# A change to a kernel

A Trainium2 kernel in raw Bass. Each change is traced through the code before it is run; then its result is given, and at the end why.

## The inputs

From the reference program:

~~~python
kernel_name = 'mk_xattn_ffn_d2_seqx_r4_f7cb9f'
~~~

The reference program's inputs, by name, type and shape:

~~~text
x: float32 [16, 128, 512]
ctx_2048: float32 [16, 128, 512]
mask_BxS2_bk0: bool [16, 128]
L0_xattn_decay: float32 []
L0_xattn_W_in: float32 [512, 512]
L0_xattn_b_in: float32 [512]
L0_xattn_W_out: float32 [512, 512]
L0_xattn_b_out: float32 [512]
L0_xattn_gamma: float32 [512]
L0_xattn_beta: float32 [512]
L0_ffn_w_gate: float32 [2048, 512]
L0_ffn_w_up: float32 [2048, 512]
L0_ffn_w_down: float32 [512, 2048]
L0_ffn_ln_weight: float32 [2048]
L1_ffn_gate_w: float32 [8, 512]
L1_ffn_w_gate: float32 [8, 256, 512]
L1_ffn_w_up: float32 [8, 256, 512]
L1_ffn_w_down: float32 [8, 512, 256]
L1_ffn_sh_gate: float32 [512, 512]
L1_ffn_sh_up: float32 [512, 512]
L1_ffn_sh_down: float32 [512, 512]
L1_ffn_se_gate_w: float32 [1, 512]
~~~

## The kernel

This version passes the check below. Parts that the changes do not touch are left out, as marked.

~~~python
from contextlib import ExitStack
import numpy as np
import concourse.bass as bass
from concourse import mybir
ALU = mybir.AluOpType
ACT = mybir.ActivationFunctionType
AX = mybir.AxisListType
F32 = mybir.dt.float32
BF16 = mybir.dt.bfloat16
F16 = mybir.dt.float16
U8 = mybir.dt.uint8
U32 = mybir.dt.uint32
P = 128
MAGIC = 1.5 * 2.0 ** 23
LN_EPS = 1e-5
# ... lines 16 to 18 left out
WSCALE = 64.0
MASKED = -1e30
def pipelined(eng, body, tiles):
    body(0, 0, True, False, False)
    body(1, 1, True, True, False)
    with eng.Fori(0, (tiles - 2) // 2) as i:
        for j in range(2):
            body(i * 2 + 2 + j, j, True, True, True)
    if tiles % 2:
# ... lines 28 to 33 stand in the diff
    with eng.Fori(0, (tiles - 2) // 2) as i:
        for j in range(2):
            body(i * 2 + 2 + j, j)
    if tiles % 2:
        body(tiles - 1, 0)
def model_kernel(nc, x, ctx_in, ctxT_in, mask, decay, w_inT, b_in, w_outT, b_out, gamma, beta,
                 f_gateT, f_upT, f_downT, ln_weight, routerT, e_gateT, e_upT, e_downT,
                 s_gateT, s_upT, s_downT, se_gateT, out):
    B, S, D = x.shape
    T = B * S // P
    DC = D // P
    I = f_gateT.shape[1]
    IC = I // P
    NE, _, H = e_gateT.shape
    HC = H // P
    NSH = s_gateT.shape[1] // H
    NBLK = 2 * T + NE - 1
    CH = 512
    NCH = I // CH
    RAW = DC * 2 * H + HC * D
    ATT_SCALE = float(D) ** -0.5
    assert S == P and D == CH and T % 2 == 0
    es = ExitStack()
    with es:
        def sb(name, shape, dt):
            return es.enter_context(nc.sbuf_tensor(name, shape, dt))
        def sem(name):
            return es.enter_context(nc.semaphore(name))
        x_sb = sb("x_sb", [P, T, D], F32)
        big = sb("big", [P, 28672], F32)
# ... lines 64 to 66 left out
        reg_c = sb("reg_c", [P, 8192], F32)
        reg_x = sb("reg_x", [P, DC * T * P], BF16)
        pair = sb("pair", [P, 2 * D], F32)
        gamma_b, beta_b = pair[:, 0:D], pair[:, D:2 * D]
        extra = sb("extra", [P, 1296], F32)
# ... lines 72 to 74 left out
        ident = sb("ident", [P, P], F32)
        small = sb("small", [P, 960], F32)
        cols = [0]
        def tiny(n):
            cols[0] += n
            assert cols[0] <= 960
            return small[:, cols[0] - n:cols[0]]
        ctx_sb = reg_a[:].rearrange("p (t d) -> p t d", t=T)
# ... lines 83 to 109 left out
        junk = reg_b[:, 3072:3072 + I // 2].bitcast(BF16)
        abs_part = tiny(3 * DC)
# ... lines 112 to 118 stand in the diff
        tmp16 = tiny(T)
        rstd = tiny(T)
        neg_half = tiny(T)
# ... lines 122 to 129 left out
        rlim = tiny(2)
        rrec = tiny(2)
# ... lines 132 to 144 stand in the diff
        ve1 = tiny(2)
        rs1 = tiny(2)
        nmax = tiny(2)
# ... lines 148 to 160 stand in the diff
        rt_raw = extra[:, 1152:1152 + DC * (NE + 1)].rearrange("p (c e) -> p c e", c=DC)
        rt_hi = extra[:, 1190:1208].bitcast(F16).rearrange("p (c e) -> p c e", c=DC)
        rt_lo = extra[:, 1208:1226].bitcast(F16).rearrange("p (c e) -> p c e", c=DC)
        TE = T * NE
        routed_h = extra[:, 1228:1228 + TE // 2].bitcast(BF16)
        cmp_row = extra[0:1, 0:NBLK * NE].rearrange("p (n e) -> p n e", n=NBLK)
        def routing(n):
            return extra[:, TE * n:TE * (n + 1)].rearrange("p (t e) -> p t e", t=T)
        logit, first, second, cand, scr, iota8 = [routing(n) for n in range(6)]
        carry, before = routing(6), routing(7)
        m1, m2, least1, least2, w1, w2, sgate = [tiny(T) for _ in range(7)]
        e_pair = tiny(2 * T).rearrange("p (k t) -> p k t", k=2)
# ... lines 173 to 181 left out
        expert_f = xq[:, 0, 4 * NBLK:6 * NBLK].bitcast(F32)
        tokens_of = tiny(NBLK).bitcast(U32)
        expert_of = tiny(NBLK).bitcast(U32)
        token_now = tiny(2).bitcast(U32)
        GT = CH // P
        NG = T // GT
        sg_s = pair[:].rearrange("p (s n) -> p s n", s=2)
        hT_s = [v.bitcast(F16).rearrange("p (k c n) -> p k c n", k=2, c=HC) for v in (tail, last_x)]
        xg = extra[:, 0:1024].bitcast(F16).rearrange("p (s n) -> p s n", s=2)
        xgT = tail.bitcast(F16).rearrange("p (s n) -> p s n", s=2)
        sg_r = pair[:, 0:2 * H].rearrange("p (s n) -> p s n", s=2)
# ... lines 193 to 199 stand in the diff
        x_landed = sem("x_landed")
        rows_landed = sem("rows_landed")
# ... lines 202 to 204 left out
        raw_landed = [sem(f"raw{i}_landed") for i in range(3)]
# ... lines 206 to 247 left out
        mask_landed = sem("mask_landed")
        ctx2_landed = sem("ctx2_landed")
        dve_c = sem("dve_c")
        ve_done = sem("ve_done")
        rs_done = sem("rs_done")
        xh_done = sem("xh_done")
        xh_tr = sem("xh_tr")
        xhT_done = sem("xhT_done")
        score_mm = sem("score_mm")
        nmax_done = sem("nmax_done")
        prob_done = sem("prob_done")
        prob_tr = sem("prob_tr")
        probT_done = sem("probT_done")
        read_mm = sem("read_mm")
        x3_done = sem("x3_done")
        rt_landed = sem("rt_landed")
        rt_done = sem("rt_done")
        iota_done = sem("iota_done")
        dve_d = sem("dve_d")
        vd_done = sem("vd_done")
        rd_done = sem("rd_done")
        xn_done = sem("xn_done")
        xn_tr = sem("xn_tr")
        xnT_done = sem("xnT_done")
        logit_mm = sem("logit_mm")
# ... lines 273 to 279 stand in the diff
        hot_done = sem("hot_done")
        rank_mm = sem("rank_mm")
# ... lines 282 to 286 left out
        experts_known = sem("experts_known")
# ... lines 288 to 295 left out
        xg_tr = sem("xg_tr")
        xgT_hi = sem("xgT_hi")
        xgT_lo = sem("xgT_lo")
        hr_hi = sem("hr_hi")
        hr_lo = sem("hr_lo")
        hT_done = sem("hT_done")
# ... lines 302 to 305 left out
        w_hi_done = sem("w_hi_done")
        w_lo_done = sem("w_lo_done")
        gu_mm = sem("gu_mm")
        silu_d = sem("silu_d")
        hd_done = sem("hd_done")
        hd_tr = sem("hd_tr")
        dn_mm = sem("dn_mm")
        acc_done = sem("acc_done")
# ... lines 314 to 319 stand in the diff
        table = nc.dram_tensor("token_table", [P * NBLK, 1], U32).ap()
        y_dram = nc.dram_tensor("expert_rows", [NBLK * P, D], F32).ap()
# ... lines 322 to 324 left out
        ctxT_v = ctxT_in.rearrange("b (c p) m -> p c b m", p=P)
# ... lines 326 to 330 left out
        flat_raw = [reg_b, reg_c, reg_a]
        def alone(eng):
# ... lines 333 to 343 stand in the diff
        def _(sp):
            for v, r in ((b_in, b_in_row), (b_out, b_out_row)):
                sp.dma_start(r, v.rearrange("(a n) -> a n", a=1)).then_inc(rows_landed, 16)
            sp.dma_start(decay_row, decay).then_inc(rows_landed, 16)
            sp.dma_start(ctx_sb, ctx_v).then_inc(ctx_landed, 16)
# ... lines 349 to 351 left out
            sp.dma_start(w_in_sb, w_inT.rearrange("(c p) e -> p c e", p=P)).then_inc(win_landed, 16)
            sp.dma_start(w_out_sb, w_outT.rearrange("(c p) e -> p c e", p=P)).then_inc(win_landed, 16)
            for v, r in ((gamma, gamma_b), (beta, beta_b)):
                sp.dma_start(r[:], v.partition_broadcast(P)).then_inc(vec_landed, 16)
            sp.dma_start(raw_sb[0], raw_v[0]).then_inc(raw_landed[0], 16)
            sp.dma_start(raw_sb[1], raw_v[1]).then_inc(raw_landed[1], 16)
            sp.wait_ge(cbar_mm, 1)
            sp.dma_start(raw_sb[2], raw_v[2]).then_inc(raw_landed[2], 16)
# ... lines 360 to 405 stand in the diff
            by_pairs(sp, store_rows, NBLK)
            for g in range(NG):
                sp.wait_ge(acc_done, T + (g + 1) * GT)
                sp.dma_start(out_v[:, g * GT:(g + 1) * GT, :], x_sb[:, g * GT:(g + 1) * GT, :]).then_inc(stored, 16)
            sp.wait_ge(stored, 16 * NG)
        @block.gpsimd
        def _(pool):
            pool.memset(ident[:], 0.0).then_inc(consts_ready, 1)
# ... lines 414 to 435 left out
            with pool.Fori(0, T // 2) as i:
                for j in range(2):
# ... lines 438 to 444 left out
                    alone(pool)
                    pool.tensor_scalar(ms[:, j:j + 1], sumsq[:, j:j + 1], 1.0 / I, RMS_EPS, ALU.mult, ALU.add)\
                        .then_inc(ms_done, 1)
# ... lines 448 to 458 stand in the diff
            pool.iota(iota_n, pattern=[[1, NBLK]], base=0, channel_multiplier=0,
# ... lines 460 to 463 left out
            pool.memset(ones_h, 1.0).then_inc(iota_done, 1)
# ... lines 465 to 475 stand in the diff
                for t in range(T):
                    pool.indirect_dma_start(table, bass.IndirectOffsetOnAxis(place_u[:, a, t:t + 1], 0),
                                            token_id[:, t:t + 1], None).then_inc(table_written, 16)
            pool.wait_ge(table_landed, 16)
            pool.wait_ge(experts_known, 1)
            for j in range(2):
                pool.wait_ge(xn_stored[j], T // 2 * 16)
# ... lines 483 to 503 left out
        def _(act):
# ... lines 505 to 527 left out
            def ffn(t, j, now, back1, back2):
# ... lines 529 to 541 left out
                if back1:
                    act.wait_ge(s_h_done, t)
                    act.activation(hl_buf[:, 1 - j, :], hl_buf[:, 1 - j, :], ACT.Copy, bias=MAGIC,
                                   scale=s_h[:, 1 - j:2 - j]).then_inc(hs_done, 1)
                silu(3)
                if now:
                    act.wait_ge(h_done, t * NCH + NCH + 2)
# ... lines 549 to 585 stand in the diff
            act.activation(e_pair, e_pair, ACT.Exp).then_inc(eexp_done, 1)
            def shared(v):
                for g in range(NG):
                    for c in range(HC):
                        m = (v * NG + g) * HC + c
# ... lines 591 to 593 left out
                        act.activation(sg_s[:, m % 2, :], bank[m % 2], ACT.Silu, scale=1.0 / WSCALE).then_inc(s_silu, 1)
# ... lines 595 to 601 left out
            for j in range(2):
                act.wait_ge(xn_stored[j], T // 2 * 16)
            shared(0)
            act.sem_inc(y_ready, 2)
            def routed(t, j, now, back1, back2):
                b = 1 - j
                if isinstance(t, int) and t == 1:
                    act.wait_ge(s_down_mm, T)
                    for n in range((NE + 1) * NPC, (NE + 2) * NPC):
                        split_high(n)
# ... lines 612 to 622 stand in the diff
                        act.wait_ge(y_stored[j], slot_count(t - 2))
                    act.activation(y_out[:, j, :], bank[4 + j], ACT.Copy).then_inc(y_ready, 1)
            pipelined(act, routed, NBLK)
# ... lines 626 to 629 left out
        def _(pe):
# ... lines 631 to 674 left out
            def ffn(t, j, now, back1, back2):
# ... lines 676 to 688 left out
                if back2:
                    pe.wait_ge(hq_done, t + 1)
                    for half, sem_h in ((0, hqT_a), (1, hqT_b)):
                        for c in range(IC // 2):
                            k = half * IC // 2 + c
                            last = pe.transpose(bank[4 + half].bitcast(BF16)[:, c * P:(c + 1) * P],
# ... lines 695 to 697 left out
                if back2:
# ... lines 699 to 702 left out
                    for k in range(IC):
                        last = pe.matmul(bank[6 + j], hqT[:, k, :], wq_down[:, k, :],
                                         start=(k == 0), stop=(k == IC - 1))
                    last.then_inc(down_mm, 1)
# ... lines 707 to 753 stand in the diff
            def shared_down(v, g, dn):
                for k in range(GT):
                    n = (v * NG + g) * GT + k
                    if n >= 2:
                        pe.wait_ge(acc_done, n - 1)
                    if k == 0:
                        pe.wait_ge(s_hi, (v * NG + g + 1) * HC)
                        pe.wait_ge(s_lo, (v * NG + g + 1) * HC)
                    i = 0
                    for part, ww in ((0, 0), (0, 1), (1, 0)):
                        for c in range(HC):
                            last = pe.matmul(bank[4 + n % 2], hT_s[g % 2][:, part, c, k * P:(k + 1) * P],
                                             dn[ww][:, c, :], start=(i == 0), stop=(i == 3 * HC - 1))
# ... lines 767 to 773 stand in the diff
                        m = (v * NG + g) * HC + c
                        if m >= 2:
                            pe.wait_ge(s_hid, m - 1)
                        for x_or_y, at, done in ((0, 0, s_gate_mm), (2, H, s_up_mm)):
                            i = 0
                            for part, ww in ((0, 0), (0, 1), (1, 0)):
                                for k in range(DC):
                                    last = pe.matmul(bank[x_or_y + m % 2],
# ... lines 782 to 789 left out
            def weights_of(e):
                w = w_all[:, e, :] if isinstance(e, int) else w_all[:, bass.ds(e, 1), :].rearrange("p a w -> p (a w)")
                gu = [w[:, p * RAW:p * RAW + DC * 2 * H].rearrange("p (c i) -> p c i", c=DC) for p in range(2)]
                dn = [w[:, p * RAW + DC * 2 * H:(p + 1) * RAW].rearrange("p (c o) -> p c o", c=HC) for p in range(2)]
                return gu, dn
            pe.wait_ge(xnT_done, T)
            shared(0)
            pe.wait_ge(w_lo_done, (NE + 1) * NPC)
            pe.wait_ge(experts_known, 1)
            pe.wait_ge(acc_done, T)
# ... lines 800 to 808 stand in the diff
                        pe.wait_ge(hd_done, t - 2)
                    n = 0
                    for part, ww in ((0, 0), (0, 1), (1, 0)):
                        if part == 1:
                            pe.wait_ge(xgT_lo, t)
                        for c in range(DC):
                            at = (part * DC + c) * P
                            last = pe.matmul(bank[b], xgT[:, b, at:at + P], gu[ww][:, c, :],
# ... lines 817 to 853 left out
        def _(dve):
            dve.sem_inc(h_done, 2)
            dve.sem_inc(hq_done, 2)
            def tile(buf, t):
                return buf[:, bass.ds(t, 1), :].rearrange("p a d -> p (a d)")
# ... lines 859 to 984 left out
            def ffn(t, j, now, back1, back2):
# ... lines 986 to 1017 left out
                if back1:
                    dve.wait_ge(hs_done, t)
                    dve.tensor_scalar(hq, hl_buf[:, b, :], MAGIC, None, ALU.subtract).then_inc(hq_done, 1)
                if back2:
                    dve.wait_ge(down_mm, t - 1)
# ... lines 1023 to 1089 stand in the diff
            n = 2 * T
            dve.wait_ge(logit_done, 2 * T)
            dve.wait_ge(iota_done, 1)
            def wide(v):
                return v.unsqueeze(2).to_broadcast([P, T, NE])
            def step(ins):
                ins.then_inc(dve_d, 1)
# ... lines 1097 to 1170 left out
            dve.wait_ge(dve_d, n + 5)
            step(dve.scalar_tensor_tensor(place, place, 1.0 - NBLK * P, slot, ALU.mult, ALU.add))
            dve.wait_ge(dve_d, n + 6)
            dve.tensor_copy(place_u, place).then_inc(place_done, 1)
            n += 6
            step(dve.tensor_tensor(cmp_row, iota_n[0:1, :].unsqueeze(2).to_broadcast([1, NBLK, NE]),
                                   ends[0:1, :].unsqueeze(1).to_broadcast([1, NBLK, NE]), ALU.is_ge))
# ... lines 1178 to 1184 stand in the diff
                    t = g * GT + k
                    m = v * T + t
# ... lines 1187 to 1189 left out
                    dve.scalar_tensor_tensor(x_sb[:, t, :], bank[4 + m % 2], sgate[:, t:t + 1], x_sb[:, t, :],
                                             ALU.mult, ALU.add).then_inc(acc_done, 1)
            def routed_sum(t):
                for a, w in ((0, w1), (1, w2)):
                    i = 2 * t + a
                    dve.wait_ge(ya_landed[i % (2 * NPC)], 16 * (i // (2 * NPC) + 1))
                    if a:
                        dve.wait_ge(ya_used, i)
                    dve.scalar_tensor_tensor(x_sb[:, t, :], ya[:, i % (2 * NPC), :], w[:, t:t + 1], x_sb[:, t, :],
                                             ALU.mult, ALU.add).then_inc(ya_used, 1)
            def shared(v):
# ... lines 1201 to 1206 stand in the diff
                                                 ALU.mult, ALU.mult).then_inc(s_hid, 1)
                        dve.wait_ge(s_hi, m + 1)
                        dve.tensor_tensor(hT_s[g % 2][:, 1, c, :], sg_s[:, m % 2, :], hT_s[g % 2][:, 0, c, :],
                                          ALU.subtract).then_inc(s_lo, 1)
                        if v == 0:
                            for k in range(NPC):
# ... lines 1213 to 1221 stand in the diff
                b = 1 - j
# ... lines 1223 to 1242 stand in the diff
           L0_xattn_gamma, L0_xattn_beta, L0_ffn_w_gate, L0_ffn_w_up, L0_ffn_w_down, L0_ffn_ln_weight, L1_ffn_gate_w,
           L1_ffn_w_gate, L1_ffn_w_up, L1_ffn_w_down, L1_ffn_sh_gate, L1_ffn_sh_up, L1_ffn_sh_down, L1_ffn_se_gate_w):
# ... lines 1245 to 1269 left out
~~~

## The check

Each version is built for the chip and then run in the instruction-level simulator with its race detector on. The run must end, and the outputs must be finite and agree with the reference within bounds. A version can fail by a data race, a semaphore race, a deadlock, NaN or inf, wrong values, a read of memory that it has not written, or a refusal by the build. The simulator fills memory that was never written with NaN and refuses most reads of bytes that still belong to an earlier tile.

## Change 1, to the kernel above

~~~diff
--- before.py
+++ after.py
@@ -28,6 +28,15 @@
         body(tiles - 1, 0, True, True, True)
     body(tiles, tiles % 2, False, True, True)
     body(tiles + 1, (tiles + 1) % 2, False, False, True)
+def staged(eng, body, tiles, depth):
+    head = depth + depth % 2
+    for n in range(head):
+        body(n, n % 2, lambda k: n - k >= 0)
+    with eng.Fori(0, (tiles - head) // 2) as i:
+        for j in range(2):
+            body(i * 2 + (head + j), j, lambda k: True)
+    for n in range(tiles, tiles + depth):
+        body(n, n % 2, lambda k: n - k < tiles)
 def by_pairs(eng, body, tiles):
     body(0, 0)
     body(1, 1)
@@ -112,7 +121,8 @@
         wabs = tiny(3)
         wmean = tiny(3)
         wscale = tiny(3)
-        stats = tiny(6 * T).rearrange("p (t s) -> p t s", s=6)
+        stats_flat = tiny(6 * T)
+        stats = stats_flat.rearrange("p (t s) -> p t s", s=6)
         mean2 = tiny(T)
         mean = tiny(T)
         vpe = tiny(T)
@@ -132,13 +142,14 @@
         s_h = tiny(2)
         dq_h = tiny(2)
         ctxT_sb = reg_b[:].rearrange("p (c n) -> p c n", c=DC)
-        mask_sb = reg_x[:, 0:T * P // 2].bitcast(U8)
-        negb = reg_x[:, 1024:1024 + 2 * T * P].bitcast(F32).rearrange("p (t m) -> p t m", t=T)
+        mask_sb = extra[:, 0:T * P // 4].bitcast(U8)
+        negb = reg_x[:, 0:2 * T * P].bitcast(F32).rearrange("p (t m) -> p t m", t=T)
         xh = pair[:].rearrange("p (s d) -> p s d", s=2)
-        xhT = reg_c[:, 1024:2048].rearrange("p (s d) -> p s d", s=2)
-        smx = reg_c[:, 2048:2304].rearrange("p (s d) -> p s d", s=2)
-        prob = reg_c[:, 2304:2560].rearrange("p (s d) -> p s d", s=2)
-        probT = reg_c[:, 2560:2816].rearrange("p (s d) -> p s d", s=2)
+        xhT = big[:, 0:1024].rearrange("p (s d) -> p s d", s=2)
+        xn = big[:, 1024:2048].rearrange("p (s d) -> p s d", s=2)
+        smx = big[:, 2048:2304].rearrange("p (s d) -> p s d", s=2)
+        prob = big[:, 2304:2560].rearrange("p (s d) -> p s d", s=2)
+        probT = big[:, 2560:2816].rearrange("p (s d) -> p s d", s=2)
         valid = tiny(T)
         st1 = tiny(12).rearrange("p (s k) -> p s k", s=2)
         mv = tiny(4).rearrange("p (s k) -> p s k", s=2)
@@ -148,13 +159,17 @@
         rsum = tiny(2)
         rv = tiny(2)
         rv2 = tiny(2)
+        st2 = stats_flat[:, 0:12].rearrange("p (s k) -> p s k", s=2)
+        mv2 = stats_flat[:, 12:16].rearrange("p (s k) -> p s k", s=2)
+        ve2 = stats_flat[:, 16:18]
+        rs2 = stats_flat[:, 18:20]
         xnT = reg_c[:].bitcast(F16).rearrange("p (c n) -> p c n", c=2 * DC)
         tail = big[:, 9 * RAW:9 * RAW + 1024]
-        xhl = tail.bitcast(F16).rearrange("p (s n) -> p s n", s=2)
         RS = 1024
         NPC = RAW // RS
-        stage = reg_x[:, 0:2 * NPC * RS].bitcast(F32).rearrange("p (s w) -> p s w", s=NPC)
+        stage = reg_x[:, 0:2 * RAW].bitcast(F32)
         last_x = reg_x[:, 2 * NPC * RS:2 * NPC * RS + 2048].bitcast(F32)
+        xhl = last_x.bitcast(F16).rearrange("p (s n) -> p s n", s=2)
         w_all = big[:, 0:(NE + 1) * RAW].bitcast(F16).rearrange("p (e w) -> p e w", e=NE + 1)
         lower_h = extra[:, 1024:1024 + P // 2].bitcast(BF16)
         ones_h = extra[:, 1088:1088 + P // 2].bitcast(BF16)
@@ -193,7 +208,7 @@
         h_hl = pair[:, 2 * H:4 * H].bitcast(F16).rearrange("p (s n) -> p s n", s=2)
         hT_r = xq
         y_out = last_x.rearrange("p (s n) -> p s n", s=2)
-        ya = stage[:].rearrange("p s w -> p (s w)").rearrange("p (s n) -> p s n", n=D)
+        ya = stage.rearrange("p (s n) -> p s n", n=D)
         psum = es.enter_context(nc.psum_tensor("psum", [P, 8 * CH], F32))
         bank = [psum[:, i * CH:(i + 1) * CH] for i in range(8)]
         consts_ready = sem("consts_ready")
@@ -273,7 +288,8 @@
         edif_done = sem("edif_done")
         eexp_done = sem("eexp_done")
         weights_done = sem("weights_done")
-        w_landed = [sem(f"w{i}_landed") for i in range(NPC)]
+        w_landed = [sem(f"w{i}_landed") for i in range(NE + 2)]
+        ctxT_landed = [sem(f"ctxT{i}_landed") for i in range(4)]
         xhl_hi_done = sem("xhl_hi_done")
         xhl_done = sem("xhl_done")
         xn_stored = [sem(f"xn{i}_stored") for i in range(2)]
@@ -314,6 +330,7 @@
         stored = sem("stored")
         lnw_landed = sem("lnw_landed")
         smx_done = sem("smx_done")
+        mask_done = sem("mask_done")
         rv_done = sem("rv_done")
         logit_done = sem("logit_done")
         xn_dram = nc.dram_tensor("xn_rows", [T * P, 2 * D], F16).ap()
@@ -333,11 +350,14 @@
             eng.nop(nofuse=True)
         def slot_count(t):
             return (t // 2) * 16
+        def raw_unit(u):
+            return big[:, (u + 1) * RAW:(u + 2) * RAW] if u < NE else stage
         def piece_of(n, part):
             u, k = divmod(n, NPC)
-            e = u - 1 if 1 <= u <= NE else NE
             at = part * RAW + k * RS
-            return w_all[:, e, at:at + RS]
+            return w_all[:, u % (NE + 1), at:at + RS]
+        def raw_piece_of(n):
+            return raw_unit(n // NPC)[:, n % NPC * RS:(n % NPC + 1) * RS]
         def raw_piece(m, c):
             return flat_raw[m][:, c * 4 * CH:(c + 1) * 4 * CH]
         @block.sync
@@ -360,46 +380,42 @@
             sp.wait_ge(wq_done, 3)
             sp.dma_start(lnw_b, ln_weight.partition_broadcast(P)).then_inc(lnw_landed, 16)
             sp.dma_start(ctx_sb, ctx_v).then_inc(ctx2_landed, 16)
+            sp.dma_start(mask_sb, mask.partition_broadcast(P)).then_inc(mask_landed, 16)
             sp.wait_ge(x2_done, T)
-            for c in range(DC):
-                sp.dma_start(ctxT_sb[:, c, :].rearrange("p (b m) -> p b m", b=T), ctxT_v[:, c]).then_inc(ctx2_landed, 16)
-            sp.dma_start(mask_sb, mask.partition_broadcast(P)).then_inc(mask_landed, 16)
+            for q in range(4):
+                for c in range(DC):
+                    sp.dma_start(ctxT_sb[:, c, :].rearrange("p (b m) -> p b m", b=T)[:, q * T // 4:(q + 1) * T // 4, :],
+                                 ctxT_v[:, c, q * T // 4:(q + 1) * T // 4, :]).then_inc(ctxT_landed[q], 16)
             with nc.allow_non_contiguous_dma(reason="router columns are narrow"):
                 sp.dma_start(rt_raw[:, :, 0:NE], routerT.rearrange("(c p) e -> p c e", p=P)).then_inc(rt_landed, 16)
                 sp.dma_start(rt_raw[:, :, NE:NE + 1], se_gateT.rearrange("(c p) e -> p c e", p=P)).then_inc(rt_landed, 16)
             sp.wait_ge(iota_done, 3)
             sp.dma_start(table.rearrange("(p n) a -> p (n a)", n=NBLK), zeros).then_inc(table_cleared, 16)
-            def load_weights(n):
-                u, k = divmod(n, NPC)
-                s = n % NPC
-                if n >= NPC:
-                    sp.wait_ge(w_lo_done, n - NPC + 1)
+            def load_weights(u):
                 if 1 <= u <= NE:
                     gate_w, up_w, down_w = e_gateT[u - 1], e_upT[u - 1], e_downT[u - 1]
                 else:
                     v = u // NE
                     gate_w, up_w, down_w = [s_gateT[:, v * H:(v + 1) * H], s_upT[:, v * H:(v + 1) * H],
                                             s_downT[v * H:(v + 1) * H, :]]
-                if k < NPC - 1:
-                    pieces = stage[:, s, :].rearrange("p (c g i) -> p c g i", c=2, g=2)
-                    for g, w in ((0, gate_w), (1, up_w)):
-                        sp.dma_start(pieces[:, :, g, :], w[k * 2 * P:(k + 1) * 2 * P, :]
-                                     .rearrange("(c p) i -> p c i", p=P)).then_inc(w_landed[s], 16)
-                else:
-                    sp.dma_start(stage[:, s, :].rearrange("p (c o) -> p c o", c=HC),
-                                 down_w.rearrange("(c p) o -> p c o", p=P)).then_inc(w_landed[s], 32)
-            sp.wait_ge(x3_done, T)
-            for n in range(NPC):
-                load_weights(n)
+                raw = raw_unit(u)
+                gu = raw[:, 0:DC * 2 * H].rearrange("p (c g i) -> p c g i", c=DC, g=2)
+                for g, w in ((0, gate_w), (1, up_w)):
+                    sp.dma_start(gu[:, :, g, :], w.rearrange("(c p) i -> p c i", p=P)).then_inc(w_landed[u], 16)
+                sp.dma_start(raw[:, DC * 2 * H:].rearrange("p (c o) -> p c o", c=HC),
+                             down_w.rearrange("(c p) o -> p c o", p=P)).then_inc(w_landed[u], 16)
+            for u in range(3):
+                load_weights(u)
             for t in range(T):
                 sp.wait_ge(xhl_done, t + 1)
                 sp.dma_start(xn_dram[t * P:(t + 1) * P, :], xhl[:, t % 2, :]).then_inc(xn_stored[t % 2], 16)
-            for n in range(NPC, (NE + 1) * NPC):
-                load_weights(n)
+            sp.wait_ge(x3_done, T)
+            for u in range(3, NE + 1):
+                load_weights(u)
             sp.wait_ge(table_written, 2 * T * 16)
             sp.dma_start(tokens_of, table.rearrange("(p n) a -> p (n a)", n=NBLK)).then_inc(table_landed, 16)
-            for n in range((NE + 1) * NPC, (NE + 2) * NPC):
-                load_weights(n)
+            sp.wait_ge(w_lo_done, (NE + 1) * NPC)
+            load_weights(NE + 1)
             def store_rows(n, j):
                 sp.wait_ge(y_ready, n + 3)
                 sp.dma_start(y_dram[bass.ds(n * P, P), :], y_out[:, j, :]).then_inc(y_stored[j], 16)
@@ -448,11 +464,6 @@
                     pool.wait_ge(ms_done, t + 1)
                     pool.tensor_tensor(rinv[:, j:j + 1], ms[:, j:j + 1], neg_half[:, 0:1], ALU.pow)\
                         .then_inc(rinv_done, 1)
-            with pool.Fori(0, T // 2) as i:
-                for j in range(2):
-                    pool.wait_ge(ve_done, i * 2 + j + 1)
-                    pool.tensor_tensor(rs1[:, j:j + 1], ve1[:, j:j + 1], neg_half[:, 0:1], ALU.pow)\
-                        .then_inc(rs_done, 1)
             pool.wait_ge(x2_done, T)
             pool.iota(iota8, pattern=[[0, T], [1, NE]], base=0, channel_multiplier=0,
                       allow_small_or_imprecise_dtypes=True).then_inc(iota_done, 1)
@@ -465,11 +476,17 @@
             pool.wait_ge(iota_done, 6)
             pool.affine_select(out=lower_h, in_=lower_h, compare_op=ALU.is_gt, fill=0.0, base=0,
                                pattern=[[1, P]], channel_multiplier=-1).then_inc(iota_done, 1)
-            with pool.Fori(0, T // 2) as i:
-                for j in range(2):
-                    pool.wait_ge(vd_done, i * 2 + j + 1)
-                    pool.tensor_tensor(rs1[:, j:j + 1], ve1[:, j:j + 1], neg_half[:, 0:1], ALU.pow)\
-                        .then_inc(rd_done, 1)
+            def attend(n, j, on):
+                if on(0):
+                    pool.wait_ge(ve_done, n + 1)
+                    pool.tensor_tensor(rs1[:, j:j + 1], ve1[:, j:j + 1], neg_half[:, 0:1], ALU.pow).then_inc(rs_done, 1)
+                b = 1 - j
+                if on(3):
+                    pool.wait_ge(vd_done, n - 2)
+                    pool.tensor_tensor(rs2[:, b:b + 1], ve2[:, b:b + 1], neg_half[:, 0:1], ALU.pow).then_inc(rd_done, 1)
+                    pool.wait_ge(xhl_hi_done, n - 2)
+                    pool.tensor_tensor(xhl[:, b, D:2 * D], xn[:, b, :], xhl[:, b, 0:D], ALU.subtract).then_inc(xhl_done, 1)
+            staged(pool, attend, T, 5)
             pool.wait_ge(table_cleared, 16)
             pool.wait_ge(place_done, 1)
             for a in range(2):
@@ -549,37 +566,39 @@
                     act.activation(junk, h_buf[:, j, :], ACT.Square,
                                    accum_out=sumsq[:, j:j + 1]).then_inc(sq_done, 1)
             pipelined(act, ffn, T)
-            def attend(t, j, now, back1, back2):
-                if now:
-                    act.wait_ge(xh_tr, t + 1)
-                    act.activation(xhT[:, j, :], bank[j], ACT.Copy).then_inc(xhT_done, 1)
-                if back1:
-                    act.wait_ge(nmax_done, t)
-                    act.activation(prob[:, 1 - j, :], smx[:, 1 - j, :], ACT.Exp, bias=nmax[:, 1 - j:2 - j],
-                                   accum_out=rsum[:, 1 - j:2 - j]).then_inc(prob_done, 1)
-                    act.wait_ge(prob_tr, t)
-                    act.activation(probT[:, 1 - j, :], bank[5 - j][:, 0:P], ACT.Copy).then_inc(probT_done, 1)
-            pipelined(act, attend, T)
             act.wait_ge(rt_landed, 32)
             act.activation(rt_hi, rt_raw, ACT.Copy, scale=WSCALE).then_inc(rt_done, 1)
-            def route(t, j, now, back1, back2):
+            def attend(n, j, on):
                 b = 1 - j
-                if now:
-                    act.wait_ge(xn_done, t + 1)
-                    if not isinstance(t, int) or t >= 2:
-                        act.wait_ge(xn_tr, t - 1)
-                        act.wait_ge(xn_stored[j], slot_count(t))
-                    act.activation(xhl[:, j, 0:D], xh[:, j, :], ACT.Copy).then_inc(xhl_hi_done, 1)
-                if back1:
-                    act.wait_ge(xn_tr, t)
+                if on(1):
+                    act.wait_ge(xh_tr, n)
+                    act.activation(xhT[:, b, :], bank[7 * b], ACT.Copy).then_inc(xhT_done, 1)
+                if on(2):
+                    act.wait_ge(prob_tr, n - 1)
+                    act.activation(probT[:, j, :], bank[2][:, 0:P], ACT.Copy).then_inc(probT_done, 1)
+                if on(4):
+                    act.wait_ge(xn_tr, n - 3)
                     alone(act)
-                    act.activation(xnT[:, :, bass.ds((t - 1) * P, P)],
-                                   bank[b].bitcast(F16).rearrange("p (c n) -> p c n", c=2 * DC),
+                    act.activation(xnT[:, :, bass.ds((n - 4) * P, P)],
+                                   bank[5].bitcast(F16).rearrange("p (c n) -> p c n", c=2 * DC),
                                    ACT.Copy).then_inc(xnT_done, 1)
-            pipelined(act, route, T)
+                if on(3):
+                    act.wait_ge(xn_done, n - 2)
+                    if not isinstance(n, int) or n - 3 >= 2:
+                        act.wait_ge(xn_tr, n - 4)
+                        act.wait_ge(xn_stored[b], (n - 3) // 2 * 16)
+                    act.activation(xhl[:, b, 0:D], xn[:, b, :], ACT.Copy).then_inc(xhl_hi_done, 1)
+                if on(1):
+                    act.wait_ge(nmax_done, n)
+                    act.activation(prob[:, b, :], smx[:, b, :], ACT.Exp, bias=nmax[:, b:b + 1],
+                                   accum_out=rsum[:, b:b + 1]).then_inc(prob_done, 1)
+            staged(act, attend, T, 5)
             def split_high(n):
-                act.wait_ge(w_landed[n % NPC], 32 * (n // NPC + 1))
-                act.activation(piece_of(n, 0), stage[:, n % NPC, :], ACT.Copy, scale=WSCALE).then_inc(w_hi_done, 1)
+                if n % NPC == 0:
+                    act.wait_ge(w_landed[n // NPC], 48)
+                    if n >= NPC:
+                        act.wait_ge(w_lo_done, n)
+                act.activation(piece_of(n, 0), raw_piece_of(n), ACT.Copy, scale=WSCALE).then_inc(w_hi_done, 1)
             for n in range(NPC):
                 split_high(n)
             act.wait_ge(edif_done, 1)
@@ -612,11 +631,12 @@
                 if back1:
                     act.wait_ge(gu_mm, t)
                     act.activation(sg_r[:, b, :], bank[b][:, 0:H], ACT.Silu, scale=1.0 / WSCALE).then_inc(silu_d, 1)
-                    act.wait_ge(hd_done, t)
-                    act.activation(h_hl[:, b, 0:H], sg_r[:, b, :], ACT.Copy).then_inc(hr_hi, 1)
                 if now:
                     act.wait_ge(xg_tr, t + 1)
                     act.activation(xgT[:, j, 0:D], bank[2].bitcast(F16)[:, 0:D], ACT.Copy).then_inc(xgT_hi, 1)
+                if back1:
+                    act.wait_ge(hd_done, t)
+                    act.activation(h_hl[:, b, 0:H], sg_r[:, b, :], ACT.Copy).then_inc(hr_hi, 1)
                 if back2:
                     act.wait_ge(dn_mm, t - 1)
                     if not isinstance(t, int) or t >= 4:
@@ -707,47 +727,50 @@
                 gate_up(2)
                 gate_up(3)
             pipelined(pe, ffn, T)
-            def attend(t, j, now, back1, back2):
-                if now:
-                    if isinstance(t, int) and t == 0:
-                        pe.wait_ge(ctx2_landed, 16 * (DC + 1))
-                    pe.wait_ge(xh_done, t + 1)
+            pe.wait_ge(rt_done, 2)
+            pe.wait_ge(ctx2_landed, 16)
+            pe.wait_ge(ctxT_landed[0], 16 * DC)
+            def attend(n, j, on):
+                b = 1 - j
+                if on(1):
+                    pe.wait_ge(xh_done, n)
                     for c in range(DC):
-                        last = pe.transpose(bank[j][:, c * P:(c + 1) * P], xh[:, j, c * P:(c + 1) * P], ident[:])
+                        last = pe.transpose(bank[7 * b][:, c * P:(c + 1) * P], xh[:, b, c * P:(c + 1) * P], ident[:])
                     last.then_inc(xh_tr, 1)
-                    pe.wait_ge(xhT_done, t + 1)
-                    for c in range(DC):
-                        last = pe.matmul(bank[2 + j][:, 0:P], xhT[:, j, c * P:(c + 1) * P],
-                                         ctxT_sb[:, c, bass.ds(t * P, P)], start=(c == 0), stop=(c == DC - 1))
-                    last.then_inc(score_mm, 1)
-                if back1:
-                    pe.wait_ge(prob_done, t)
-                    pe.transpose(bank[5 - j][:, 0:P], prob[:, 1 - j, :], ident[:]).then_inc(prob_tr, 1)
-                    pe.wait_ge(probT_done, t)
-                    pe.matmul(bank[7 - j], probT[:, 1 - j, :], ctx_sb[:, bass.ds(t - 1, 1), :]
-                              .rearrange("p a d -> p (a d)"), start=True, stop=True).then_inc(read_mm, 1)
-            pipelined(pe, attend, T)
-            pe.wait_ge(rt_done, 2)
-            def route(t, j, now, back1, back2):
-                if now:
-                    pe.wait_ge(xhl_hi_done, t + 1)
-                    pe.wait_ge(xhl_done, t + 1)
-                    if not isinstance(t, int) or t >= 2:
-                        pe.wait_ge(xnT_done, t - 1)
+                if on(2):
+                    pe.wait_ge(prob_done, n - 1)
+                    pe.transpose(bank[2][:, 0:P], prob[:, j, :], ident[:]).then_inc(prob_tr, 1)
+                if on(4):
+                    pe.wait_ge(xhl_done, n - 3)
                     for c in range(2 * DC):
-                        last = pe.transpose(bank[j].bitcast(F16)[:, c * P:(c + 1) * P],
+                        last = pe.transpose(bank[5].bitcast(F16)[:, c * P:(c + 1) * P],
                                             xhl[:, j, c * P:(c + 1) * P], ident16[:])
                     last.then_inc(xn_tr, 1)
-                if back1:
-                    pe.wait_ge(xnT_done, t)
-                    n = 0
+                if on(1):
+                    if isinstance(n, int) and n == T // 4 + 1:
+                        for q in range(1, 4):
+                            pe.wait_ge(ctxT_landed[q], 16 * DC)
+                    pe.wait_ge(xhT_done, n)
+                    for c in range(DC):
+                        last = pe.matmul(bank[1][:, 0:P], xhT[:, b, c * P:(c + 1) * P],
+                                         ctxT_sb[:, c, bass.ds((n - 1) * P, P)], start=(c == 0), stop=(c == DC - 1))
+                    last.then_inc(score_mm, 1)
+                if on(5):
+                    pe.wait_ge(xnT_done, n - 4)
+                    if not isinstance(n, int) or n > 5:
+                        pe.wait_ge(logit_done, n * 2 - 10)
+                    i = 0
                     for part, ww in ((0, rt_hi), (0, rt_lo), (1, rt_hi)):
                         for c in range(DC):
-                            last = pe.matmul(bank[3 - j][:, 0:NE + 1], xnT[:, part * DC + c, bass.ds((t - 1) * P, P)],
-                                             ww[:, c, :], start=(n == 0), stop=(n == 3 * DC - 1))
-                            n += 1
+                            last = pe.matmul(bank[6][:, 0:NE + 1], xnT[:, part * DC + c, bass.ds((n - 5) * P, P)],
+                                             ww[:, c, :], start=(i == 0), stop=(i == 3 * DC - 1))
+                            i += 1
                     last.then_inc(logit_mm, 1)
-            pipelined(pe, route, T)
+                if on(2):
+                    pe.wait_ge(probT_done, n - 1)
+                    pe.matmul(bank[3 + j], probT[:, j, :], ctx_sb[:, bass.ds(n - 2, 1), :]
+                              .rearrange("p a d -> p (a d)"), start=True, stop=True).then_inc(read_mm, 1)
+            staged(pe, attend, T, 5)
             pe.wait_ge(hot_done, 1)
             pe.matmul(bank[6][:, 0:TE], lower_h, routed_h, start=True, stop=True)
             pe.matmul(bank[7][:, 0:TE], ones_h, routed_h, start=True, stop=True).then_inc(rank_mm, 1)
@@ -767,7 +790,7 @@
                             i += 1
                     last.then_inc(s_down_mm, 1)
             def shared(v):
-                gu, dn = weights_of(NE)
+                gu, dn = weights_of(0)
                 pe.wait_ge(w_lo_done, NPC if v == 0 else (NE + 2) * NPC)
                 for g in range(NG):
                     for c in range(HC):
@@ -800,9 +823,9 @@
             def routed(t, j, now, back1, back2):
                 b = 1 - j
                 if back1:
-                    gu, _ = weights_of(pe.value_load(expert_of[0:1, bass.ds(t - 1, 1)], min_val=0, max_val=NE - 1))
+                    gu, _ = weights_of(pe.value_load(expert_of[0:1, bass.ds(t - 1, 1)], min_val=1, max_val=NE))
                 if back2:
-                    _, dn = weights_of(pe.value_load(expert_of[0:1, bass.ds(t - 2, 1)], min_val=0, max_val=NE - 1))
+                    _, dn = weights_of(pe.value_load(expert_of[0:1, bass.ds(t - 2, 1)], min_val=1, max_val=NE))
                 if back1:
                     pe.wait_ge(xgT_hi, t)
                     if not isinstance(t, int) or t >= 3:
@@ -1023,67 +1046,66 @@
                     dve.scalar_tensor_tensor(tile(x_sb, t - 2), bank[6 + j], dq_h[:, j:j + 1], tile(x_sb, t - 2),
                                              ALU.mult, ALU.add).then_inc(x2_done, 1)
             pipelined(dve, ffn, T)
-            dve.wait_ge(mask_landed, 16)
-            dve.tensor_reduce(valid, mask_sb.rearrange("p (t m) -> p t m", t=T), AX.X, ALU.max).then_inc(dve_c, 1)
-            dve.tensor_scalar(negb.rearrange("p t m -> p (t m)"), mask_sb, -1.0, -MASKED, ALU.add, ALU.mult)\
-               .then_inc(dve_c, 1)
-            dve.wait_ge(dve_c, 2)
             dve.wait_ge(x2_done, T)
-            def norm_start(t, j, k, chain, out_sem):
-                dve.bn_stats(st1[:, j, :], tile(x_sb, t)).then_inc(chain, 1)
+            def norm_start(t, st, mv, ve, chain, k, out_sem):
+                dve.bn_stats(st, tile(x_sb, t)).then_inc(chain, 1)
                 dve.wait_ge(chain, k + 1)
                 alone(dve)
-                dve.bn_aggr(mv[:, j, :], st1[:, j, :]).then_inc(chain, 1)
+                dve.bn_aggr(mv, st).then_inc(chain, 1)
                 dve.wait_ge(chain, k + 2)
-                dve.tensor_scalar(ve1[:, j:j + 1], mv[:, j, 1:2], LN_EPS, None, ALU.add).then_inc(out_sem, 1)
-            def attend(t, j, now, back1, back2):
+                dve.tensor_scalar(ve, mv[:, 1:2], LN_EPS, None, ALU.add).then_inc(out_sem, 1)
+            def attend(n, j, on):
                 b = 1 - j
-                if now:
-                    norm_start(t, j, t * 2 + 2, dve_c, ve_done)
-                if back1:
-                    dve.wait_ge(score_mm, t)
-                    dve.scalar_tensor_tensor(smx[:, b, :], bank[3 - j][:, 0:P], ATT_SCALE, tile(negb, t - 1),
+                if on(0):
+                    norm_start(n, st1[:, j, :], mv[:, j, :], ve1[:, j:j + 1], dve_c, n * 2, ve_done)
+                if on(3):
+                    dve.wait_ge(x3_done, n - 2)
+                    alone(dve)
+                    norm_start(n - 3, st2[:, b, :], mv2[:, b, :], ve2[:, b:b + 1], dve_d, (n - 3) * 2, vd_done)
+                if isinstance(n, int) and n == 0:
+                    dve.wait_ge(mask_landed, 16)
+                    dve.tensor_reduce(valid, mask_sb.rearrange("p (t m) -> p t m", t=T), AX.X, ALU.max)\
+                       .then_inc(mask_done, 1)
+                    dve.tensor_scalar(negb.rearrange("p t m -> p (t m)"), mask_sb, -1.0, -MASKED, ALU.add, ALU.mult)\
+                       .then_inc(mask_done, 1)
+                    dve.wait_ge(rt_done, 1)
+                    dve.scalar_tensor_tensor(rt_lo, rt_raw, WSCALE, rt_hi, ALU.mult, ALU.subtract).then_inc(rt_done, 1)
+                    dve.wait_ge(mask_done, 2)
+                if on(1):
+                    dve.wait_ge(score_mm, n)
+                    dve.scalar_tensor_tensor(smx[:, b, :], bank[1][:, 0:P], ATT_SCALE, tile(negb, n - 1),
                                              ALU.mult, ALU.add).then_inc(smx_done, 1)
-                    dve.wait_ge(smx_done, t)
+                    dve.wait_ge(smx_done, n)
                     dve.tensor_reduce(nmax[:, b:b + 1], smx[:, b, :], AX.X, ALU.max, negate=True)\
                        .then_inc(nmax_done, 1)
-                if back2:
-                    dve.wait_ge(read_mm, t - 1)
+                if on(3):
+                    dve.wait_ge(rd_done, n - 2)
+                    dve.tensor_scalar(xn[:, b, :], tile(x_sb, n - 3), mv2[:, b, 0:1], rs2[:, b:b + 1],
+                                      ALU.subtract, ALU.mult).then_inc(xn_done, 1)
+                if on(0):
+                    dve.wait_ge(rs_done, n + 1)
+                    dve.tensor_scalar(xh[:, j, :], tile(x_sb, n), mv[:, j, 0:1], rs1[:, j:j + 1],
+                                      ALU.subtract, ALU.mult).then_inc(xh_done, 1)
+                if on(2):
                     dve.reciprocal(rv[:, j:j + 1], rsum[:, j:j + 1]).then_inc(rv_done, 1)
-                    dve.wait_ge(rv_done, (t - 2) * 2 + 1)
-                    dve.tensor_tensor(rv2[:, j:j + 1], rv[:, j:j + 1], valid[:, bass.ds(t - 2, 1)], ALU.mult)\
+                if on(5):
+                    dve.wait_ge(logit_mm, n - 4)
+                    dve.tensor_scalar(tile(logit, n - 5), bank[6][:, 0:NE], 1.0 / WSCALE, None, ALU.mult)\
+                       .then_inc(logit_done, 1)
+                    dve.tensor_scalar(e_pair[:, 1, bass.ds(n - 5, 1)], bank[6][:, NE:NE + 1], -1.0 / WSCALE,
+                                      None, ALU.mult).then_inc(logit_done, 1)
+                if on(2):
+                    dve.wait_ge(rv_done, n * 2 - 3)
+                    dve.tensor_tensor(rv2[:, j:j + 1], rv[:, j:j + 1], valid[:, bass.ds(n - 2, 1)], ALU.mult)\
                        .then_inc(rv_done, 1)
-                    dve.wait_ge(rv_done, (t - 2) * 2 + 2)
-                    dve.scalar_tensor_tensor(tile(x_sb, t - 2), bank[6 + j], rv2[:, j:j + 1], tile(x_sb, t - 2),
+                    dve.wait_ge(rv_done, n * 2 - 2)
+                    dve.wait_ge(read_mm, n - 1)
+                    dve.scalar_tensor_tensor(tile(x_sb, n - 2), bank[3 + j], rv2[:, j:j + 1], tile(x_sb, n - 2),
                                              ALU.mult, ALU.add).then_inc(x3_done, 1)
-                if now:
-                    dve.wait_ge(rs_done, t + 1)
-                    dve.tensor_scalar(xh[:, j, :], tile(x_sb, t), mv[:, j, 0:1], rs1[:, j:j + 1],
-                                      ALU.subtract, ALU.mult).then_inc(xh_done, 1)
-            pipelined(dve, attend, T)
-            dve.wait_ge(x3_done, T)
-            dve.wait_ge(rt_done, 1)
-            dve.scalar_tensor_tensor(rt_lo, rt_raw, WSCALE, rt_hi, ALU.mult, ALU.subtract).then_inc(rt_done, 1)
-            def route(t, j, now, back1, back2):
-                if now:
-                    norm_start(t, j, t * 2, dve_d, vd_done)
-                    dve.wait_ge(rd_done, t + 1)
-                    dve.tensor_scalar(xh[:, j, :], tile(x_sb, t), mv[:, j, 0:1], rs1[:, j:j + 1],
-                                      ALU.subtract, ALU.mult).then_inc(xn_done, 1)
-                if back2:
-                    dve.wait_ge(logit_mm, t - 1)
-                    dve.tensor_scalar(tile(logit, t - 2), bank[2 + j][:, 0:NE], 1.0 / WSCALE, None, ALU.mult)\
-                       .then_inc(logit_done, 1)
-                    dve.tensor_scalar(e_pair[:, 1, bass.ds(t - 2, 1)], bank[2 + j][:, NE:NE + 1], -1.0 / WSCALE,
-                                      None, ALU.mult).then_inc(logit_done, 1)
-                if now:
-                    dve.wait_ge(xhl_hi_done, t + 1)
-                    dve.tensor_tensor(xhl[:, j, D:2 * D], xh[:, j, :], xhl[:, j, 0:D], ALU.subtract)\
-                       .then_inc(xhl_done, 1)
-            pipelined(dve, route, T)
+            staged(dve, attend, T, 5)
             def split_low(n):
                 dve.wait_ge(w_hi_done, n + 1)
-                dve.scalar_tensor_tensor(piece_of(n, 1), stage[:, n % NPC, :], WSCALE, piece_of(n, 0),
+                dve.scalar_tensor_tensor(piece_of(n, 1), raw_piece_of(n), WSCALE, piece_of(n, 0),
                                          ALU.mult, ALU.subtract).then_inc(w_lo_done, 1)
             for n in range(NPC):
                 split_low(n)
@@ -1178,7 +1200,7 @@
             dve.wait_ge(dve_d, n + 1)
             step(dve.reduce_sum(expert_f[0:1, :], cmp_row, AX.X))
             dve.wait_ge(dve_d, n + 2)
-            dve.tensor_scalar(expert_of[0:1, :], expert_f[0:1, :], float(NE - 1), None, ALU.min).then_inc(experts_known, 1)
+            dve.tensor_scalar(expert_of[0:1, :], expert_f[0:1, :], float(NE - 1), 1.0, ALU.min, ALU.add).then_inc(experts_known, 1)
             n += 2
             def shared_sum(v, g):
                 for k in range(GT):
@@ -1201,6 +1223,9 @@
                 for g in range(NG):
                     for c in range(HC):
                         m = (v * NG + g) * HC + c
+                        if v and m > NG * HC:
+                            for k in range(2):
+                                routed_sum((m - NG * HC - 1) * 2 + k)
                         dve.wait_ge(s_up_mm, m + 1)
                         dve.wait_ge(s_silu, m + 1)
                         dve.scalar_tensor_tensor(sg_s[:, m % 2, :], bank[2 + m % 2], 1.0 / WSCALE, sg_s[:, m % 2, :],
@@ -1213,9 +1238,9 @@
                                 split_low(NPC + (g * HC + c) * NPC + k)
                         if c == 0 and g:
                             shared_sum(v, g - 1)
-                    if v:
-                        for k in range(GT):
-                            routed_sum(g * GT + k)
+                if v:
+                    routed_sum(T - 2)
+                    routed_sum(T - 1)
                 shared_sum(v, NG - 1)
             shared(0)
             def routed(t, j, now, back1, back2):
@@ -1223,20 +1248,21 @@
                 if isinstance(t, int) and t == 1:
                     for m in range((NE + 1) * NPC, (NE + 2) * NPC):
                         split_low(m)
+                if back2:
+                    dve.wait_ge(hd_tr, t - 1)
+                    dve.tensor_copy(hT_r[:].bitcast(F16)[:, j, :], bank[6 + j].bitcast(F16)[:, 0:2 * H])\
+                       .then_inc(hT_done, 1)
                 if back1:
                     dve.wait_ge(silu_d, t)
                     dve.scalar_tensor_tensor(sg_r[:, b, :], bank[b][:, H:2 * H], 1.0 / WSCALE, sg_r[:, b, :],
                                              ALU.mult, ALU.mult).then_inc(hd_done, 1)
+                if now:
+                    dve.wait_ge(xg_tr, t + 1)
+                    dve.tensor_copy(xgT[:, j, D:2 * D], bank[3].bitcast(F16)[:, 0:D]).then_inc(xgT_lo, 1)
+                if back1:
                     dve.wait_ge(hr_hi, t)
                     dve.tensor_tensor(h_hl[:, b, H:2 * H], sg_r[:, b, :], h_hl[:, b, 0:H], ALU.subtract)\
                        .then_inc(hr_lo, 1)
-                if now:
-                    dve.wait_ge(xg_tr, t + 1)
-                    dve.tensor_copy(xgT[:, j, D:2 * D], bank[3].bitcast(F16)[:, 0:D]).then_inc(xgT_lo, 1)
-                if back2:
-                    dve.wait_ge(hd_tr, t - 1)
-                    dve.tensor_copy(hT_r[:].bitcast(F16)[:, j, :], bank[6 + j].bitcast(F16)[:, 0:2 * H])\
-                       .then_inc(hT_done, 1)
             pipelined(dve, routed, NBLK)
             shared(1)
 def kernel(x, ctx_2048, mask_BxS2_bk0, L0_xattn_decay, L0_xattn_W_in, L0_xattn_b_in, L0_xattn_W_out, L0_xattn_b_out,
~~~

### Trace

1. Hunks in order.
- `staged` is added: a software pipeline with `depth` 5.
- `stats_flat` is exposed, and `st2`, `mv2`, `ve2`, `rs2` become views in its first 20 columns.
- `mask_sb` moves to `extra`, `negb` to `reg_x` from 0, `xhT/xn/smx/prob/probT` to `big[0:2816]`, and `xhl` to `last_x`. `stage` is now flat, and `ya` is a view taken directly from it.
- Semaphores: `w_landed` becomes one per unit, and `ctxT_landed[4]` and `mask_done` are new.
- `raw_unit`, `piece_of` and `raw_piece_of` set new weight slots.
- SP: earlier mask load, ctxT in quarters, whole-unit weight loads.
- Pool, ACT, PE and DVE: the two loops `attend` and `route` merge into one `staged` attend on banks 0 to 7.
- `weights_of(0)` serves the shared expert, and `expert_of` is shifted by one.
- `routed_sum` is interleaved, and the routed bodies are reordered.

2. Sizes. `assert D == CH` gives D=512 and DC=4. Taking NE=8, H=256 and HC=2 gives RAW=3072, and 9*3072+1024=28672 matches `big` exactly. T=16 fits `reg_x` of DC*T*P=8192 and `last_x` at 6144:8192. NPC=3 and NBLK=39. `mask_sb` is 512 words, or 2048 bytes, which equals T*P. Nothing grows.

3. Do weight slots overwrite live raw data? Unit u lands in slot u+1 for u<8, and in `stage` for 8 and 9. Splitting unit 1 writes slot 1, which held raw unit 0. ACT runs `act.wait_ge(w_lo_done, n)` at n=3, so all three low splits of unit 0 are over. Unit 9 goes to slot 0, behind `s_down_mm` T, and its raw load waits for `w_lo_done` 27 (3 plus 8*3). Experts 0..7 map to slots 1..8 through `ALU.min, ALU.add` and `min_val=1, max_val=NE`. Closed.

4. Do raw loads hit attend buffers? Units 0..2 write `big[3072:12288]` while attend's `xhT`, `xn`, `smx`, `prob` and `probT` use 0:2816 and its `ctx_sb` and `ctxT_sb` start at 12288. Units 3..7 overlay `ctx_sb` and `ctxT_sb`, and unit 8 overlays `negb` (`reg_x` 0:4096), only after `x3_done` T. `xhl` sits in `last_x`, outside `stage`. `hT_s[1]` reuses it after both `xn_stored` waits. Closed.

5. Does the mask collide in `extra`? It covers words 0:512. `iota8` is at 640:768 and `rt_raw` at 1152. `logit` writes start at n=5 on DVE, after the n=0 mask reads. The uses of `extra` in left-out lines cannot be traced.

6. Loop trips: head=6, prologue n=0..5, loop n=6..15, epilogue n=16..20. Parity holds, since head is even. `n == T // 4 + 1` is 5, a prologue trip, and tile 4 is the first of quarter 1. Each `ctxT_landed[q]` reaches 64 as waited.

7. Deadlock in attend? Body n on PE: `xh_tr` n needs `xh_done` n from DVE body n-1. Then come `prob_done` n-1 (ACT body n-1), `xhl_done` n-3 (Pool body n-1) and `xhT_done` n (ACT body n, first operation). DVE then gets `score_mm` n and `rd_done` n-2, which Pool gives before waiting for `xhl_hi_done` n-2. ACT reaches that after `xn_done` n-2. `logit_mm` n-4 needs `logit_done` 2n-10, which DVE body n-1 has supplied. No cycle.

8. PSUM reuse.
- Bank 1: PE overwrites after `prob_done` n-1, which follows `nmax_done` and the smx read.
- Bank 2: `probT_done` was waited in the previous body.
- Bank 5: PE waits `xhl_done` n-3, hence `xhl_hi_done` n-3. ACT issues that after the on(4) copy of the same body, so tile n-5 was read.
- Bank 6: direct `logit_done` wait.
- Bank 4 at n=17: `prob_done` 16 follows DVE body 16's `nmax_done`, and DVE body 15's x3 came before it.
All closed.

9. The removed DVE back2 block had `dve.wait_ge(read_mm, t - 1)` before `dve.reciprocal(rv[:, j:j + 1], rsum[:, j:j + 1])`. Now the reciprocal runs first and `read_mm` is waited later. `rsum` is written by ACT's Exp through `accum_out=rsum[:, b:b + 1]`, signalled by `prob_done`. DVE never waits on `prob_done`. What orders the two?

10. Middle trip n=8: DVE reads `rsum[0]` for tile 6, written in ACT body 7 with `prob_done` 7. Earlier in the same body DVE waited for `score_mm` 8. PE issues that matmul after its `prob_done` 7 wait in on(2). Ordered. The same holds at n=2 and up to n=16.

11. Last trip n=17: on(1) is 16<16, false, while on(2) is 15<16, true. `score_mm` is therefore not waited. DVE body 17 does `x3_done` 15 (own), norm of tile 14 (own `dve_d`), `rd_done` 15, xn, then the reciprocal of `rsum[1]`. The writer is ACT body 16 with b=1, giving `prob_done` 16.

12. Can `rd_done` 15 carry that order? Pool body 17 needs `vd_done` 15 from DVE itself, plus Pool body 16, whose last wait is `xhl_hi_done` 14. ACT body 16 issues that increment in on(3), before its on(1) Exp. So Exp of tile 15 is not implied.

13. Can DVE body 16 carry it? Its waits are `score_mm` 16 (PE saw `prob_done` 15), `rd_done` 14, `logit_mm` 12 and `read_mm` 15. PE body 16 reaches `read_mm` 15 through `probT_done` 15, `xnT_done` 12 and `logit_done`. None includes `prob_done` 16, which PE first waits for in body 17. DVE takes `read_mm` 16, which does imply it, only after the reciprocal. The read of `rsum[1]` and its ACT write have no ordering path.

14. Remaining places. `routed_sum` covers tiles 0..13 for m=9..15, then 14 and 15. At m=8+2g tiles 0..4g-1 are summed before `shared_sum(1, g-1)`, so the store on `acc_done` stays valid. In the routed body, `hd_tr` t-1 depends on `hr_lo` t-1 from the previous DVE body as far as the lines show.

15. Forecast: slots, banks and counts hold. The epilogue trip n=17 leaves an unordered ACT write and DVE read of `rsum[1]`. Timing may often put Exp first, but a detector that goes by ordering would report it before values are compared.

Verdict before the run: it fails with a data race (chance of passing: 22 in 100).

### Result

The version failed with a data race.

~~~text
RaceCondition: Single-core race (core 0)
READ(small) without proper synchronization with prior op WRITE(small) which is Activation instruction #228, but this READ is only synchronized with Activation instructions through #227.
Prior Instruction I-1014 : ACT Activation wait:S[nmax_done]>=16 out=[dt.float32@big_set+2432:[[28672, 128], [1, 128]], dt.float32@small_set+589:[[960, 128], [1, 1]]] in=[dt.float32@big_set+2176:[[28672, 128], [1, 128]], dt.float32@small_set+587:[[960, 128], [1, 1]], 1, 0] func=ActivationFunctionType.Exp  update:S[prob_done]++1
Current Instruction I-4601 : DVE Reciprocal out=[dt.float32@small_set+591:[[960, 128], [1, 1]]] in=[dt.float32@small_set+589:[[960, 128], [1, 1]]]  update:S[rv_done]++1
~~~

## Trying a fix

Steps 11 to 13 found it. Activation instruction #228 is the Exp of tile 15 (`nmax_done` 16), writing `rsum[1]` at small column 589; the I-4601 reciprocal is synchronized only through #227. It needs `prob_done` n-1, waited directly before the read.

~~~diff
--- before.py
+++ after.py
@@ -1088,4 +1088,5 @@
                                       ALU.subtract, ALU.mult).then_inc(xh_done, 1)
                 if on(2):
+                    dve.wait_ge(prob_done, n - 1)
                     dve.reciprocal(rv[:, j:j + 1], rsum[:, j:j + 1]).then_inc(rv_done, 1)
                 if on(5):
~~~

Before the reciprocal of tile n-2, `prob_done` n-1 is exactly the count its Exp gives, at n=17 the count 16. ACT issues it in body n-1 after `nmax_done` n-1 and `xn_done` n-3, both from DVE body n-1, so no cycle arises. No space or increment is added. The remaining risk is a later fault that this race hid, in the weight slots, the routed reorder or left-out uses of `extra`. Chance of passing: 80 in 100.

The patched version passed the check.

The pass confirms that `prob_done` n-1 before the reciprocal supplies the missing order; the patched version was not run on a chip. The patch cures the fault. Up to n=16 the earlier `score_mm` n wait already implied it, so only n=17 gains order, and there the reciprocal needs it. No part of the change is given up. The printed lines show no second place to mend. The pass does not prove the left-out uses of `extra` in general.

## Why change 1 failed

The deciding rule is in the Trainium skill's architecture page: engines run in parallel and synchronize only through semaphores. In the first kernel `dve.wait_ge(read_mm, t - 1)` stood before the reciprocal and implied that the Exp was over, through `probT_done`, `prob_tr` and `prob_done`. A chip is exposed too: a late Exp would let the reciprocal take tile 13's sum. Whether timing would ever allow it was not run.

The trace in hindsight. The forecast before the first run was right. Step 11 decided it, by noticing that `score_mm` is not waited for at n=17, and steps 12 and 13, which close the other paths, hold as well. Step 2 took NE=8, H=256 and T=16 as given; the message's row size 28672 and its `nmax_done` 16 fit them. Step 5 left uses of `extra` in left-out lines open, and step 14 took the `hd_tr` dependence from unprinted PE lines. The patched version keeps both and passes, which settles them for the simulator only.

To carry over. When a software pipeline is reordered so that a read moves ahead of its wait, check whether another wait now covers it, and redo the check in the prologue and epilogue trips where the stage that holds that wait is switched off.
